# A change to a kernel

A Trainium2 kernel in raw Bass. Each change is traced through the code before it is run; then its result is given, and at the end why.

## The inputs

From the reference program:

~~~python
kernel_name = 'mk_seq_preln_d1_jaxref_r4_bfeaa9'
_drawn_inputs = setup_inputs
def setup_inputs(seed: int=0):
    np.random.seed(seed)
    _w = jnp.asarray
    def _L0_attn_setup():
        import jax, jax.numpy as jnp
        import numpy as np
        from jax import lax
        DIM = 256
        B, N = (4, 1024)
        def _rmsnorm(x, gamma):
            scale = jnp.asarray(x.shape[-1], x.dtype) ** 0.5
            norm = jnp.sqrt(jnp.sum(x * x, axis=-1, keepdims=True))
            return x / jnp.maximum(norm, 1e-12) * scale * gamma
        key = jax.random.key(seed)
        k1, k2 = jax.random.split(key)
        x = jax.random.normal(k1, (B, N, DIM), dtype=jnp.float32)
        w_qkva = jax.random.normal(k2, (3 * DIM, DIM), dtype=jnp.float32) * DIM ** (-0.5)
        gamma = jnp.ones((DIM,), dtype=jnp.float32)
        return {'x': x, 'w_qkva': w_qkva, 'gamma': gamma}
    _L0_attn_in = _L0_attn_setup()
    def _L0_ffn_setup():
        import jax, jax.numpy as jnp
        import numpy as np
        D_MODEL = 256
        HIDDEN = 1024
        NUM_ROUTED = 7
        TOP_K = 2
        def _swiglu(x_flat, wg, wu, wd):
            g = jnp.einsum('nd,edh->enh', x_flat, wg)
            u = jnp.einsum('nd,edh->enh', x_flat, wu)
            h = jax.nn.silu(g) * u
            return jnp.einsum('enh,ehd->end', h, wd)
        key = jax.random.key(seed)
        ks = jax.random.split(key, 8)
        s = 0.02
        return {'x': jax.random.normal(ks[0], (4, 512, D_MODEL), jnp.float32), 'router_w': jax.random.normal(ks[1], (NUM_ROUTED, D_MODEL), jnp.float32) * s, 'w_gate': jax.random.normal(ks[2], (NUM_ROUTED, D_MODEL, HIDDEN), jnp.float32) * s, 'w_up': jax.random.normal(ks[3], (NUM_ROUTED, D_MODEL, HIDDEN), jnp.float32) * s, 'w_down': jax.random.normal(ks[4], (NUM_ROUTED, HIDDEN, D_MODEL), jnp.float32) * s, 'sw_gate': jax.random.normal(ks[5], (1, D_MODEL, HIDDEN), jnp.float32) * s, 'sw_up': jax.random.normal(ks[6], (1, D_MODEL, HIDDEN), jnp.float32) * s, 'sw_down': jax.random.normal(ks[7], (1, HIDDEN, D_MODEL), jnp.float32) * s}
    _L0_ffn_in = _L0_ffn_setup()
    _d = {'L0_attn_x': _L0_attn_in['x'], 'L0_attn_w_qkva': _L0_attn_in['w_qkva'], 'L0_attn_gamma': _L0_attn_in['gamma'], 'L0_ffn_router_w': _L0_ffn_in['router_w'], 'L0_ffn_w_gate': _L0_ffn_in['w_gate'], 'L0_ffn_w_up': _L0_ffn_in['w_up'], 'L0_ffn_w_down': _L0_ffn_in['w_down'], 'L0_ffn_sw_gate': _L0_ffn_in['sw_gate'], 'L0_ffn_sw_up': _L0_ffn_in['sw_up'], 'L0_ffn_sw_down': _L0_ffn_in['sw_down']}
    _x0 = _d['L0_attn_x']
    _d['L0_attn_x'] = jax.random.normal(jax.random.fold_in(jax.random.key(seed), 1), (4, 1024, 256), dtype=_x0.dtype)
    del _x0
    return _d
def setup_inputs(seed=0):
    import zlib
    import numpy as np
    out = dict(_drawn_inputs(seed))
    spreads = {'L0_attn_gamma': (1.0, 0.2)}
    factors = {'L0_ffn_router_w': 4.691,
     'L0_ffn_w_gate': 3.991,
     'L0_ffn_w_up': 3.944,
     'L0_ffn_w_down': 3.948,
     'L0_ffn_sw_gate': 2.85,
     'L0_ffn_sw_up': 2.817,
     'L0_ffn_sw_down': 2.818}
    for name, (base, spread) in spreads.items():
        noise = np.random.default_rng([zlib.crc32(name.encode()), seed]).standard_normal(out[name].shape)
        drawn = base * np.exp(spread * noise) if base else spread * noise
        out[name] = jnp.asarray(drawn.astype(out[name].dtype))
    for name, factor in factors.items():
        out[name] = (out[name] * factor).astype(out[name].dtype)
    return out
~~~

## The kernel

This version passes the check below. Parts that the changes do not touch are left out, as marked.

~~~python
from contextlib import ExitStack
import concourse.bass as bass
from concourse import mybir
F32 = mybir.dt.float32
F32R = mybir.dt.float32r
I32 = mybir.dt.int32
ALU = mybir.AluOpType
ACT = mybir.ActivationFunctionType
AX_X = mybir.AxisListType.X
P = 128
SLOT = 256
EPS = 1e-5
TINY2 = 1e-24
LOWEST = -3.0e38
def preln_scan_moe_kernel(nc, x, w_qkva, gamma, router_w, w_gate, w_up, w_down,
                          sw_gate, sw_up, sw_down, out):
    B, S, D = x.shape
    E, _, H = w_gate.shape
    N = B * S
    TILES = N // P
    CH = 512
    CT = CH // P
    NC = N // CH
    KD = D // P
    JH = H // P
    EP = 8
    TOP = 2
    ST = SLOT // P
    SHARED = N // SLOT
    SA = SHARED // 2
    SBN = SHARED - SA
# ... lines 32 to 38 stand in the diff
    x_t = x.rearrange("b (k p) d -> p (b k) d", p=P)
# ... lines 40 to 46 stand in the diff
    def piece_of(dram, n, size, a):
        v = dram.rearrange("(s b j) (a c) -> s a j b c", b=size // BK, j=BK, a=NBK)
        return v[bass.ds(n, 1), a].rearrange("s j b c -> (s j) b c")
    def rows_of(dram, slot):
        return dram.rearrange("(s t p) d -> s p t d", p=P, t=ST)[bass.ds(slot, 1)].rearrange(
            "a p t d -> p (a t) d")
    with ExitStack() as ctx:
        base = [(nc.sbuf_base + 31) // 32 * 32]
        def place(name, shape, dtype=F32, at=None):
            free = 4
            for n in shape[1:]:
                free *= n
            if at is None:
                at = base[0]
                base[0] += (free + 31) // 32 * 32
            return nc.alloc_sbuf_tensor_at(name, shape, dtype, offset=at), at
        def sb(name, shape, dtype=F32, at=None):
            return place(name, shape, dtype, at)[0]
        resid = sb("resid", [P, TILES, D])
        raw = sb("raw", [P, 3, WPART])
        w_hi, w_lo, w_at = [], [], []
        for b in range(2):
            t, at = place(f"w_hi{b}", [P, 3, WPART], F32R)
# ... lines 70 to 72 left out
        h_hi, h_at = place("h_hi", [P, JH, SLOT], F32R)
        h_lo = sb("h_lo", [P, JH, SLOT], F32R)
        xs_hi, xs_at = place("xs_hi", [P, 2, KD, SLOT], F32R)
# ... lines 76 to 84 stand in the diff
        hT_lo = sb("hT_lo", [P, 2, KD, CH], F32R, at=hT_at + 8 * KD * CH)
        a_sb = sb("a_sb", [P, 2, KD, CH], at=h_at)
# ... lines 87 to 93 left out
        zT = [sb("zT", [P, KD, CH], at=xs_at)] * (TILES // CT - 3) + [
            sb("zT_5", [P, KD, CH], at=hT_at + 8 * KD * CH), sb("zT_6", [P, KD, CH], at=hT_at),
            sb("zT_7", [P, KD, CH], at=hT_at + 4 * KD * CH)]
# ... lines 97 to 108 stand in the diff
        rT = sb("rT", [P, KD, EP])
        g_nat = sb("g_nat", [KD, P])
# ... lines 111 to 135 left out
        mix_w = sb("mix_w", [P, TOP, TILES])
        n_slots = sb("n_slots", [P, EP])
# ... lines 138 to 144 stand in the diff
        ps = ctx.enter_context(nc.psum_tensor("ps", [P, 8, 512], F32))
        def sem(name):
            return ctx.enter_context(nc.semaphore(name))
# ... lines 148 to 150 left out
        consts = sem("consts")
# ... lines 152 to 172 left out
        z_ready = sem("z_ready")
        z_out = [sem(f"z_out{g}") for g in range(NC)]
        z_ld = sem("z_ld")
        zT_psum = sem("zT_psum")
# ... lines 177 to 190 stand in the diff
        x_split = sem("x_split")
        whi_ready = [sem(f"whi_ready{k}") for k in range(3)]
# ... lines 193 to 197 left out
        h_ready = sem("h_ready")
        down_psum = sem("down_psum")
        down_free = sem("down_free")
        y_out = [sem("y_out0"), sem("y_out1")]
        got_in = [sem(f"got_in{k}") for k in range(GR)]
        mixed = sem("mixed")
        outs = sem("outs")
        PARTS = (2, 1, 0)
# ... lines 206 to 213 stand in the diff
                    down.rearrange("(j p) d -> p j d", p=P))
        raw_v = [raw[:, 0, :].rearrange("p (k h) -> p k h", k=KD),
# ... lines 216 to 218 left out
        def _(sp):
            for g in range(NC):
                sp.dma_start(resid[:, g * CT:(g + 1) * CT, :], x_t[:, g * CT:(g + 1) * CT, :]
                             ).then_inc(x_in[g], 16)
                if g == 0:
                    sp.wait_ge(small_in, 48)
            def load_x(n, slot, dram, par):
                sp.wait_ge(xT_psum, n + 1)
                for a in range(NBK):
                    sp.dma_start(x_rows[a * BK:(a + 1) * BK, par, :, :], piece_of(dram, slot, SLOT, a)
                                 ).then_inc(x_ld[par], 16)
            for k, src in enumerate(raw_rows(sw_gate[0], sw_up[0], sw_down[0])):
                sp.dma_start(raw_v[k], src).then_inc(raw_in[k], 16)
            z_v = z_dram.rearrange("(g k p) d -> g p k d", p=P, k=CT)
# ... lines 233 to 246 stand in the diff
                if g >= 1:
                    sp.wait_ge(zT_ready, g)
                if g == NC - 2:
                    sp.wait_ge(q_psum, NC)
# ... lines 251 to 258 stand in the diff
            def load_w(sources, m):
                for k in (1, 0, 2):
                    sp.wait_ge(wlo_ready[k], m)
                    sp.dma_start(raw_v[k], sources[k]).then_inc(raw_in[k], 16)
            def load_expert(r, m):
                e = sp.value_load(owner[0:1, bass.ds(r, 1)], min_val=0, max_val=E - 1)
                def of(w):
                    return w[bass.ds(e, 1)].rearrange("a r c -> (a r) c")
                load_w(raw_rows(of(w_gate), of(w_up), of(w_down)), m)
            store_z(NC - 1)
            sp.wait_ge(z_out[NC - 1], 16)
            for u in range(2):
                load_x(2 + u, 2 + u, z_dram, u)
            sp.wait_ge(routed, 1)
            load_expert(0, 1)
# ... lines 274 to 287 stand in the diff
            def store(j):
                sp.wait_ge(mixed, j * (2 * TOP * ST) + 2 * TOP * ST)
                for half in range(2):
                    if half:
                        sp.wait_ge(down_free, j + (NB0 + 2))
# ... lines 293 to 308 stand in the diff
            def own(ins):
                made[0] += 1
                ins.then_inc(pool_step, 1)
            def step(ins):
                own(ins)
                pool.wait_ge(pool_step, made[0])
# ... lines 315 to 317 left out
            own(pool.memset(eps[:, :], EPS))
            own(pool.memset(power[:, :], -0.5))
# ... lines 320 to 331 stand in the diff
                ts = slice(g * CT, (g + 1) * CT)
                pool.wait_ge(mv1_ready, g + 1)
# ... lines 334 to 347 left out
            def split_lo(k, m, buf):
                pool.wait_ge(whi_ready[k], m + 1)
                pool.tensor_tensor(w_lo[buf][:, k, :], raw[:, k, :], w_hi[buf][:, k, :].bitcast(F32),
                                   ALU.subtract).then_inc(wlo_ready[k], 1)
# ... lines 352 to 354 left out
            for g in range(NC):
                if g >= 1:
                    scales2(g - 1)
                if g + 3 < NC:
                    scales1(g + 3)
# ... lines 360 to 396 stand in the diff
                    (w_nat[:, :, :], w_qkva.rearrange("(e p) d -> p e d", p=P)),
                    (g_nat[:, :], gamma.rearrange("(k p) -> k p", p=P)),
                    (r_nat[:, :], router_w))):
                act.dma_start(dst, src).then_inc(small_in, 16)
            def h_rows(g):
                act.wait_ge(scaled1, g + 1)
                for t in range(g * CT, (g + 1) * CT):
# ... lines 404 to 410 stand in the diff
                act.wait_ge(xT_psum, n + 3)
                act.activation(xs_hi[:, par, :, :], ps[:, 6, :].rearrange("p (k n) -> p k n", k=KD),
                               ACT.Copy).then_inc(xhi_ready, 1)
            def z_rows(g):
                act.wait_ge(scaled2, g + 1)
                for t in range(g * CT, (g + 1) * CT):
                    last = act.activation(z_all[:, t, :], resid[:, t, :], ACT.Identity,
                                          scale=scale2[:, t:t + 1], bias=bias2[:, t:t + 1])
                last.then_inc(z_ready, 1)
# ... lines 420 to 426 left out
            def zT_copy():
                act.wait_ge(zT_psum, 1)
                act.wait_ge(zT_ready, NC - 1)
                act.activation(zT[NC - 1][:, :, :], ps[:, 0:2, :], ACT.Copy).then_inc(zT_ready, 1)
            h_hi_part(0)
            h_rows(1)
            for g in range(NC):
# ... lines 434 to 436 left out
                at = 2 + 2 * (g % 2)
# ... lines 438 to 453 left out
            def round_w(k, buf, load, half):
                cols = slice(half * WPART // 2, (half + 1) * WPART // 2)
                if half == 0:
                    act.wait_ge(raw_in[k], load)
# ... lines 458 to 464 stand in the diff
                    act.wait_ge(gu_psum, q + 1)
                    act.activation(silu[:, par, :, :], ps[:, 2 * par:2 * par + 2, 0:SLOT], ACT.Silu
                                   ).then_inc(silu_ready, 1)
# ... lines 468 to 474 stand in the diff
                    if p == PAIRS - 2 and not last:
                        x_hi(n + 1, 1 - u)
                    if p in between:
                        between[p]()
                if gate_up is not None:
                    for k in (1, 0):
                        for half in range(2):
# ... lines 482 to 514 stand in the diff
            slot(NB0 + SBN - 2, 0)
# ... lines 516 to 522 stand in the diff
                last = pe.transpose(ps[:, 7, KD + k * E:KD + k * E + E],
                                    r_nat[:, :].rearrange("e (p k) -> e k p", k=KD)[:, k],
                                    ident[0:E, 0:E])
            last.then_inc(prep, 1)
            for part, bank in zip(PARTS, PART_BANKS):
                for k in range(KD):
                    for e in range(KD):
                        last = pe.transpose(ps[:, bank, k * D + e * P:k * D + (e + 1) * P],
                                            w_nat[:, part * KD + e, k * P:(k + 1) * P], ident[:, :])
                last.then_inc(prep, 1)
            def turn_h(g):
# ... lines 534 to 539 left out
                for kd in range(KD):
                    for k in range(CT):
                        last = pe.transpose(ps[:, bank + kd, k * P:(k + 1) * P],
                                            z_all[:, g * CT + k, kd * P:(kd + 1) * P], ident[:, :])
                last.then_inc(hT_psum, 1)
            def turn_last_z():
                pe.wait_ge(z_ready, NC)
# ... lines 547 to 551 left out
                last.then_inc(zT_psum, 1)
            def route(g, bank):
# ... lines 554 to 561 left out
                last.then_inc(lg_psum, 1)
            def project(g, part, bank, signal):
# ... lines 564 to 571 left out
                last.then_inc(signal, 1)
            def turn_back(g, bank):
# ... lines 574 to 581 left out
                last.then_inc(o_psum, 1)
# ... lines 583 to 614 left out
            def ranks():
                pe.wait_ge(hot, 1)
                flat = tmp[:, :, :].rearrange("p t e -> p (t e)")
# ... lines 618 to 623 stand in the diff
                    for k in range(2):
                        pe.wait_ge(wlo_ready[k], m + 1)
                hi, lo = w_hi[buf], w_lo[buf]
                for p in range(PAIRS):
                    q = n * PAIRS + p
                    pe.wait_ge(gated, q + 1)
                    for j in (2 * p, 2 * p + 1):
                        if j - 1 in between:
                            between[j - 1]()
                        for part in range(2):
                            o = ps[:, 2 * (p % 2) + j % 2, part * SLOT:(part + 1) * SLOT]
                            at = [kd * H + j * P for kd in range(KD)]
                            terms = [(w, xx, kd) for kd in range(KD)
                                     for w, xx in ((hi, xs_hi), (hi, xs_lo), (lo, xs_hi))]
                            for i, (w, xx, kd) in enumerate(terms):
                                last = pe.matmul(o, w[:, part, at[kd]:at[kd] + P], xx[:, u, kd, :],
                                                 start=i == 0, stop=i == len(terms) - 1)
                    last.then_inc(gu_psum, 1)
# ... lines 642 to 645 left out
                if down is None:
                    pe.wait_ge(down_free, n + 1)
                else:
                    pe.wait_ge(res_ready, NC)
                for p in range(PAIRS):
                    pe.wait_ge(h_ready, n * PAIRS + (p + 3))
                    for j in (2 * p, 2 * p + 1):
                        for t in range(ST):
                            terms = ((h_hi, hi), (h_hi, lo), (h_lo, hi))
                            for i, (hh, w) in enumerate(terms):
                                last = pe.matmul(ps[:, 4 + t, 0:D], hh[:, j, t * P:(t + 1) * P],
# ... lines 657 to 661 left out
                last.then_inc(down_psum, 1)
            for k in range(3):
                pe.wait_ge(wlo_ready[k], 1)
            slot(0, 0, 0, between={0: last_back, 2: lambda: last_routes(NC - 3),
# ... lines 666 to 674 stand in the diff
            slot(NB0, 0, 1, m=ROUTED + 1)
            slot(NB0 + 1, 1, 1)
            with pe.Fori(1, SBN // 2) as i:
                for u in range(2):
                    slot(i * 2 + (NB0 + u), u, 1)
# ... lines 680 to 693 stand in the diff
            def statistics(g, stats, mv, signal):
                if g >= 1:
                    dve.wait_ge(signal, g)
                for k in range(CT):
                    last = dve.bn_stats(stats[:, k, :], resid[:, g * CT + k, :])
                step(last)
                for k in range(CT):
                    last = dve.bn_aggr(mv[:, g * CT + k, :], stats[:, k, :])
                last.then_inc(signal, 1)
# ... lines 703 to 716 left out
            def residual(g, bank=6, stats=True):
# ... lines 718 to 720 left out
                dve.tensor_tensor(rows, back, rows, ALU.add).then_inc(res_ready, 1)
# ... lines 722 to 726 left out
            def turn_z(g):
                dve.wait_ge(z_ld, LD * (g + 1))
# ... lines 729 to 733 left out
                last.then_inc(zT_ready, 1)
# ... lines 735 to 739 left out
            def scan(g):
# ... lines 741 to 748 left out
                last.then_inc(y_ready, 1)
# ... lines 750 to 757 left out
            def turn_x(par, nth):
                dve.wait_ge(x_ld[par], nth)
# ... lines 760 to 763 left out
                last.then_inc(xT_psum, 1)
            def x_lo(n, par):
                dve.wait_ge(xhi_ready, n + 1)
                dve.tensor_tensor(xs_lo[:, par, :, :], ps[:, 6, :].rearrange("p (k n) -> p k n", k=KD),
                                  xs_hi[:, par, :, :].bitcast(F32), ALU.subtract).then_inc(x_split, 1)
            def prepare(nth, part):
                dve.wait_ge(prep, nth + 2)
# ... lines 771 to 774 left out
                dve.wait_ge(wT_made, nth + 1)
                dve.tensor_copy(wT_hi[:, part, :, :], wT_32[:, part, :, :]).then_inc(wT_rounded, 1)
                dve.wait_ge(wT_rounded, nth + 1)
# ... lines 778 to 809 left out
            def over_experts(a):
                return a.unsqueeze(2).broadcast_to([P, TILES, EP])
            desc = DESC.unsqueeze(1).broadcast_to([P, TILES, EP])
# ... lines 813 to 819 stand in the diff
                step(dve.tensor_tensor(tmp[:, :, :], tmp[:, :, :], desc, ALU.mult))
                step(dve.tensor_reduce(col[:, :], tmp[:, :, :], AX_X, ALU.max))
# ... lines 822 to 831 left out
            def rank():
# ... lines 833 to 846 left out
            def places():
# ... lines 848 to 851 left out
                step(dve.tensor_tensor(tmp[:, :, :], before, count[:, :, :].rearrange("p e t -> p t e"),
                                       ALU.add))
# ... lines 854 to 866 stand in the diff
                        r = u * 2 * ST + p
                        if k == 0:
                            dve.wait_ge(got_in[r], nth)
                        else:
                            dve.wait_ge(mixed, j * (2 * TOP * ST) + (p + 1))
                        t = place_of(j, p)
                        row = resid[:, bass.ds(t, 1), :]
                        dve.scalar_tensor_tensor(out=row, in0=got[:, r, k:k + 1, :],
                                                 scalar=mix_w[:, k, bass.ds(t, 1)], in1=row,
                                                 op0=ALU.mult, op1=ALU.add).then_inc(mixed, 1)
            def split_lo(k, m, buf):
                for half in range(2):
                    cols = slice(half * WPART // 2, (half + 1) * WPART // 2)
                    dve.wait_ge(whi_ready[k], m + 1)
# ... lines 881 to 898 stand in the diff
                        between[p]()
                    if p == PAIRS - 3 and nth is not None:
                        dve.wait_ge(x_split, n + 1)
                        turn_x(1 - u, nth)
                    if p == PAIRS - 2 and nth is not None:
                        x_lo(n + 1, 1 - u)
                if "down" in between:
                    between["down"]()
# ... lines 907 to 913 stand in the diff
                        dve.wait_ge(mixed, back * (4 * TOP * ST) + 2 * TOP * ST * (u + 1))
                    rows = resid[:, bass.ds(shared, ST), :]
                    dve.tensor_tensor(rows, ps[:, 4:6, 0:D], rows, ALU.add).then_inc(down_free, 1)
                    dve.wait_ge(down_free, n + 2)
            def choices():
                take_logits(NC - 1, 7)
                for k in range(TOP):
                    choose(k)
# ... lines 922 to 939 stand in the diff
            B0 = NB0 // 2
            slot(NB0 - 2, 0, LD * B0, up=ROUTED + 1)
            slot(NB0 - 1, 1, LD * (B0 + 1))
            dve.wait_ge(mix_ready, TOP)
            with dve.Fori(0, SBN // 2 - 1) as i:
                for u in range(2):
                    slot(i * 2 + (NB0 + u), u, i * LD + LD * (B0 + 1 + u),
                         shared=i * (2 * ST) + (TILES // 2 + u * ST), back=i)
            i = SBN // 2 - 1
            for u in range(2):
                slot(i * 2 + NB0 + u, u, None if u else LD * (B0 + 1 + i),
                     shared=i * 2 * ST + TILES // 2 + u * ST, back=i)
# ... lines 952 to 969 left out
~~~

## The check

Each version is built for the chip and then run in the instruction-level simulator with its race detector on. The run must end, and the outputs must be finite and agree with the reference within bounds. A version can fail by a data race, a semaphore race, a deadlock, NaN or inf, wrong values, a read of memory that it has not written, or a refusal by the build. The simulator fills memory that was never written with NaN and refuses most reads of bytes that still belong to an earlier tile. The race detector takes semaphore waits and drains, with what follows from them, as order. Queue order serves between TensorE's matmuls and transposes, except in the row-tile case below; on another engine it does not order a compute instruction's write after an earlier compute instruction's read, whatever the distance. It also counts as data races, when nothing orders them, two engines on one PSUM bank and 32-partition quadrant, reads included; two matmuls from different row tiles of one tiling mode into one bank and quadrant; and two Pool instructions in which different Q7 cores both read or both write the same 16 partitions, the cores being counted from each operand's start partition. A wait on an engine's compute instruction covers its earlier compute instructions. Most reads of SBUF or PSUM bytes last written under another tensor's name are refused, padding included.

## Change 1, to the kernel above

~~~diff
--- before.py
+++ after.py
@@ -32,7 +32,9 @@
     ROUTED = (TOP * N + E * (SLOT - 1)) // SLOT
     ROUTED += ROUTED % 2
     THR = N // SLOT
-    ZEROS = 8
+    COLS = ROUTED * ST
+    GT = 8
+    CHUNKS = TOP * TILES // GT
     PAIRS = JH // 2
     WPART = KD * H
     assert B == 4 and S == 2 * CH and KD == 2 and WPART == JH * D and SA % 2 == 0 and E < EP
@@ -40,7 +42,7 @@
     out_t = out.rearrange("b (k p) d -> p (b k) d", p=P)
     z_dram = nc.dram_tensor("z_rows", [N, D], F32).ap()
     sorted_dram = nc.dram_tensor("sorted_rows", [ROUTED * SLOT, D], F32).ap()
-    y_dram = nc.dram_tensor("expert_rows", [ROUTED * SLOT, D], F32).ap()
+    y_dram = nc.dram_tensor("expert_rows", [TOP * N + P, D], F32).ap()
     BK = 32
     NBK = P // BK
     LD = 16 * NBK
@@ -76,9 +78,10 @@
         xs_lo, xs_lo_at = place("xs_lo", [P, 2, KD, SLOT], F32R)
         sb("z_in_rest", [P, KD, SLOT])
         x_rows, rows_at = place("x_rows", [P, 2, SLOT // BK, KD * BK])
-        y_rows = sb("y_rows", [P, 2, ST, D])
+        y_rows, y_at = place("y_rows", [P, 2, ST, D])
         silu = sb("silu", [P, 2, 2, SLOT])
-        h32 = sb("h32", [P, 2, 2, SLOT])
+        x_stage = sb("x_stage", [P, 2, ST, D])
+        h32_early = sb("h32_early", [P, 2, 2, SLOT], at=y_at)
         z_all = sb("z_all", [P, TILES, D], at=w_at[1])
         hT_at = w_at[1] + 4 * TILES * D
         hT_hi = sb("hT_hi", [P, 2, KD, CH], F32R, at=hT_at)
@@ -97,12 +100,21 @@
         incl = sb("incl", [P, EP, TILES], at=hT_at + 8 * KD * CH)
         cmp = sb("cmp", [P, EP, THR], at=hT_at + 8 * KD * CH + 1024)
         owner_c = sb("owner_c", [1, ROUTED, E], at=hT_at + 8 * KD * CH + 2048)
+        hot_lo = sb("hot_lo", [P, 2, GT, P], F32R, at=w_at[1])
+        hot_val = sb("hot_val", [P, 2, GT, 2, P], F32R, at=w_at[1] + 8 * GT * P)
+        hot_hi = sb("hot_hi", [P, GT, COLS], at=w_at[1] + 24 * GT * P)
+        pos_lo = sb("pos_lo", [P, TOP, TILES], at=w_at[1] + 24 * GT * P + 4 * GT * COLS)
+        pos_hi = sb("pos_hi", [P, TOP, TILES], at=w_at[1] + 24 * GT * P + 4 * GT * COLS + 4 * TOP * TILES)
+        rows_f = sb("rows_f", [P, 2, COLS], at=w_at[1] + 24 * GT * P + 4 * GT * COLS + 8 * TOP * TILES)
+        assert 24 * GT * P + 4 * GT * COLS + 8 * TOP * TILES + 8 * COLS <= 4 * TILES * D and COLS <= P
         GR = 8
         got = sb("got", [P, GR, TOP, D], at=w_at[0])
         ident = sb("ident", [P, P])
         below = sb("below", [P, P])
         ones = sb("ones", [P, P])
-        zeros = sb("zeros", [P, D])
+        count_i = sb("count_i", [P, P + 1], I32, at=w_at[0])
+        count_f = sb("count_f", [P, P])
+        lane = sb("lane", [P, 1])
         eps = sb("eps", [P, CT])
         power = sb("power", [P, CT])
         r_nat = sb("r_nat", [E, D])
@@ -138,7 +150,9 @@
         s_incl = sb("s_incl", [P, EP])
         s_base = sb("s_base", [P, EP])
         pos_f = sb("pos_f", [P, TILES])
-        pos = sb("pos", [P, TOP, TILES], I32)
+        pos_i = sb("pos_i", [P, TILES], I32)
+        idx_x = sb("idx_x", [P, COLS], I32)
+        idx_y = sb("idx_y", [P, COLS], I32)
         owner_f = sb("owner_f", [1, ROUTED])
         owner = sb("owner", [1, ROUTED], I32)
         assert base[0] <= nc.sbuf_usable_end, base[0]
@@ -177,14 +191,18 @@
         zT_ready = sem("zT_ready")
         lg_psum = sem("lg_psum")
         lg_ready = sem("lg_ready")
-        zeros_made = sem("zeros_made")
-        zero_in = sem("zero_in")
+        hot_clear = sem("hot_clear")
+        hot_made = sem("hot_made")
+        hot_used = sem("hot_used")
+        listed = sem("listed")
         hot = sem("hot")
         pre_psum = sem("pre_psum")
         gap_ready = sem("gap_ready")
         mix_ready = sem("mix_ready")
         routed = sem("routed")
-        scat = sem("scat")
+        y_free = sem("y_free")
+        gath = [sem("gath0"), sem("gath1")]
+        x_put = [sem("x_put0"), sem("x_put1")]
         x_ld = [sem("x_ld0"), sem("x_ld1")]
         xT_psum = sem("xT_psum")
         xhi_ready = sem("xhi_ready")
@@ -206,8 +224,12 @@
         PART_BANKS = (0, 1, 6)
         WARM = 18
         NB0 = SA + ROUTED
+        LISTED = 2 + CHUNKS // 2
+        assert LISTED == SA - 2
         def place_of(j, p):
             return j * ST + (p % ST + p // ST * (TILES // 2))
+        def h32_of(par, early):
+            return h32_early[:, par, :, :] if early else ps[:, 7, :].rearrange("p (j n) -> p j n", j=2)
         block = ctx.enter_context(nc.Block())
         def raw_rows(gate, up, down):
             return (gate.rearrange("(p k) h -> p k h", p=P), up.rearrange("(p k) h -> p k h", p=P),
@@ -233,14 +255,6 @@
             def store_z(g):
                 sp.wait_ge(z_ready, g + 1)
                 sp.dma_start(z_v[g], z_all[:, g * CT:(g + 1) * CT, :]).then_inc(z_out[g], 16)
-            sp.wait_ge(zeros_made, 1)
-            def fill(z):
-                lo, hi = (ROUTED * ST * n // ZEROS for n in (z, z + 1))
-                sp.dma_start(sorted_dram[lo * P:hi * P].rearrange("(k p) d -> p k d", p=P),
-                             zeros[:, :].unsqueeze(1).broadcast_to([P, hi - lo, D])
-                             ).then_inc(zero_in, 16)
-            for z in range(ZEROS - (NC - 2)):
-                fill(z)
             for g in range(NC - 1):
                 store_z(g)
                 sp.wait_ge(z_out[g], 16)
@@ -251,8 +265,6 @@
                 for a in range(NBK):
                     sp.dma_start(z_in[g][a * BK:(a + 1) * BK, :, :], piece_of(z_dram, g, CH, a)
                                  ).then_inc(z_ld, 16)
-                if g < NC - 2:
-                    fill(ZEROS - (NC - 2) + g)
                 if g == 0:
                     for u in range(2):
                         load_x(u, u, z_dram, u)
@@ -274,14 +286,26 @@
             with sp.Fori(2, SA // 2) as i:
                 for u in range(2):
                     load_x(i * 2 + u, i * 2 + u, z_dram, u)
-            sp.wait_ge(scat, 16 * TOP * TILES)
+            def put_x(r, par, nth):
+                sp.wait_ge(gath[par], nth)
+                sp.dma_start(rows_of(sorted_dram, r), x_stage[:, par, :, :]).then_inc(x_put[par], 16)
+            def load_sorted(r, par, nth):
+                sp.wait_ge(x_put[par], nth)
+                for a in range(NBK):
+                    sp.dma_start(x_rows[a * BK:(a + 1) * BK, par, :, :], piece_of(sorted_dram, r, SLOT, a)
+                                 ).then_inc(x_ld[par], 16)
+            put_x(0, 0, 16 * ST)
             with sp.Fori(0, ROUTED // 2 - 1) as i:
-                for u in range(2):
-                    load_x(i * 2 + (SA + u), i * 2 + u, sorted_dram, u)
-                    load_expert(i * 2 + (u + 1), i * 2 + (u + 2))
-            load_x(NB0 - 2, ROUTED - 2, sorted_dram, 0)
+                load_sorted(i * 2, 0, i * 16 + 16)
+                put_x(i * 2 + 1, 1, i * (16 * ST) + 16 * ST)
+                load_expert(i * 2 + 1, i * 2 + 2)
+                load_sorted(i * 2 + 1, 1, i * 16 + 16)
+                put_x(i * 2 + 2, 0, i * (16 * ST) + 32 * ST)
+                load_expert(i * 2 + 2, i * 2 + 3)
+            load_sorted(ROUTED - 2, 0, 8 * ROUTED)
+            put_x(ROUTED - 1, 1, 8 * ST * ROUTED)
             load_expert(ROUTED - 1, ROUTED)
-            load_x(NB0 - 1, ROUTED - 1, sorted_dram, 1)
+            load_sorted(ROUTED - 1, 1, 8 * ROUTED)
             load_w(raw_rows(sw_gate[0], sw_up[0], sw_down[0]), ROUTED + 1)
             for u in range(2):
                 load_x(NB0 + u, SA + u, z_dram, u)
@@ -293,16 +317,24 @@
                     t0 = j * ST + half * (TILES // 2)
                     sp.dma_start(out_t[:, bass.ds(t0, ST), :], resid[:, bass.ds(t0, ST), :]
                                  ).then_inc(outs, 16)
+            y_of = y_dram[0:TOP * N].rearrange("(k t p) d -> t p k d", k=TOP, p=P)
+            def load_got(j, u):
+                for p in range(2 * ST):
+                    r = u * 2 * ST + p
+                    sp.dma_start(got[:, r, :, :], y_of[bass.ds(place_of(j, p), 1)].rearrange(
+                        "a p k d -> p (a k) d")).then_inc(got_in[r], 16)
+            for u in range(2):
+                sp.wait_ge(y_out[u], 16 * ST * (ROUTED // 2))
+            for u in range(2):
+                load_got(u, u)
             with sp.Fori(0, SBN // 2 - 1) as i:
                 for u in range(2):
                     load_x(i * 2 + (NB0 + 2 + u), i * 2 + (SA + 2 + u), z_dram, u)
                     store(i * 2 + u)
+                    load_got(i * 2 + (2 + u), u)
             for u in range(2):
                 store(SBN - 2 + u)
             sp.wait_ge(outs, 2 * 16 * SBN)
-            for u in range(2):
-                sp.wait_ge(y_out[u], 16 + 16 * (ROUTED // 2))
-            sp.wait_ge(zero_in, 16 * ZEROS)
         @block.gpsimd
         def _(pool):
             made = [0]
@@ -320,12 +352,16 @@
             own(pool.iota(iota_i[:, 0:EP], pattern=[[-1, EP]], base=EP, channel_multiplier=0))
             own(pool.iota(iota_i[:, EP:48], pattern=[[1, 48 - EP]], base=0, channel_multiplier=0))
             own(pool.iota(iota_i[:, 48:64], pattern=[[SLOT, 16]], base=0, channel_multiplier=0))
+            own(pool.iota(count_i[:, 0:P], pattern=[[1, P]], base=0, channel_multiplier=0))
+            own(pool.iota(count_i[:, P:P + 1], pattern=[[1, 1]], base=0, channel_multiplier=1))
             pool.wait_ge(pool_step, made[0])
             pool.affine_select(out=ident[:, :], in_=ident[:, :], compare_op=ALU.not_equal, fill=1.0,
                                base=0, pattern=[[-1, P]], channel_multiplier=1).then_inc(consts, 1)
             pool.affine_select(out=below[:, :], in_=below[:, :], compare_op=ALU.is_gt, fill=0.0,
                                base=0, pattern=[[1, P]], channel_multiplier=-1).then_inc(consts, 1)
             pool.tensor_copy(iota_f[:, :], iota_i[:, :]).then_inc(consts, 1)
+            pool.tensor_copy(count_f[:, :], count_i[:, 0:P]).then_inc(consts, 1)
+            pool.tensor_copy(lane[:, :], count_i[:, P:P + 1]).then_inc(consts, 1)
             def inv_sqrt(out, a):
                 step(pool.tensor_tensor(out, a, power[:, :], ALU.pow))
             def scales1(g):
@@ -360,37 +396,44 @@
                 if 4 <= g < 7:
                     split_lo(g - 4, 0, 0)
             scales2(NC - 1)
-            pool.wait_ge(z_ready, NC)
-            pool.wait_ge(zero_in, ZEROS * 16)
-            pool.wait_ge(routed, 1)
-            for t in range(TILES):
-                for k in range(TOP):
+            for g in range(NC):
+                pool.wait_ge(z_out[g], 16)
+            pool.wait_ge(zT_psum, 1)
+            pool.memset(hot_val[:, :, :, :, :].bitcast(F32), 0.0).then_inc(hot_clear, 1)
+            def gather_x(r, par, put):
+                pool.wait_ge(xT_psum, SA + r + 1)
+                if put is not None:
+                    pool.wait_ge(x_put[par], put)
+                for t in range(ST):
                     pool.indirect_dma_start(
-                        sorted_dram, bass.IndirectOffsetOnAxis(ap=pos[:, k, t:t + 1], axis=0),
-                        z_all[:, t, :], None, bounds_check=ROUTED * SLOT - 1).then_inc(scat, 16)
+                        x_stage[:, par, t, :], None, z_dram,
+                        bass.IndirectOffsetOnAxis(ap=idx_x[:, r * ST + t:r * ST + t + 1], axis=0),
+                        bounds_check=N - 1).then_inc(gath[par], 16)
+            def scatter_y(r, par):
+                if r >= 1:
+                    pool.wait_ge(y_out[1 - par], 16 * ST * ((r - 1) // 2 + 1))
+                    pool.sem_inc(y_free, 1)
+                pool.wait_ge(down_free, SA + r + 2)
+                for t in range(ST):
+                    pool.indirect_dma_start(
+                        y_dram, bass.IndirectOffsetOnAxis(ap=idx_y[:, r * ST + t:r * ST + t + 1], axis=0),
+                        y_rows[:, par, t, :], None, bounds_check=TOP * N + P - 1).then_inc(y_out[par], 16)
+            pool.wait_ge(listed, 1)
+            gather_x(0, 0, None)
+            gather_x(1, 1, None)
             split_lo(0, 1, 1)
+            gather_x(2, 0, 16)
             split_lo(2, 1, 1)
             split_lo(0, 2, 0)
-            with pool.Fori(0, ROUTED // 2 - 1) as i:
-                for u in range(2):
-                    split_lo(2, i * 2 + (u + 2), u)
-                    split_lo(0, i * 2 + (u + 3), 1 - u)
-            split_lo(2, ROUTED, 0)
-            split_lo(0, ROUTED + 1, 1)
-            split_lo(2, ROUTED + 1, 1)
-            for u in range(2):
-                pool.wait_ge(y_out[u], 16 + 16 * (ROUTED // 2))
-            for i in range(TILES // GR):
-                for r in range(GR):
-                    t = place_of(i * 2 + r // (2 * ST), r % (2 * ST))
-                    if i:
-                        j = (i - 1) * 2 + r // (2 * ST)
-                        pool.wait_ge(mixed, 2 * TOP * ST * j + 2 * ST + r % (2 * ST) + 1)
-                    for k in range(TOP):
-                        pool.indirect_dma_start(
-                            got[:, r, k, :], None, y_dram,
-                            bass.IndirectOffsetOnAxis(ap=pos[:, k, t:t + 1], axis=0),
-                            bounds_check=ROUTED * SLOT - 1).then_inc(got_in[r], 16)
+            for r in range(ROUTED):
+                if r >= 1:
+                    scatter_y(r - 1, (r - 1) % 2)
+                split_lo(2, r + 2, r % 2)
+                if r + 3 < ROUTED:
+                    gather_x(r + 3, (r + 3) % 2, 16 * ((r + 1) // 2 + 1))
+                if r + 3 <= ROUTED + 1:
+                    split_lo(0, r + 3, 1 - r % 2)
+            scatter_y(ROUTED - 1, (ROUTED - 1) % 2)
         @block.scalar
         def _(act):
             for k, (dst, src) in enumerate((
@@ -404,7 +447,7 @@
                     last = act.activation(z_all[:, t, :], resid[:, t, :], ACT.Identity,
                                           scale=scale1[:, t:t + 1], bias=bias1[:, t:t + 1])
                 last.then_inc(h_ready1, 1)
-            act.wait_ge(consts, 3)
+            act.wait_ge(consts, 5)
             act.activation(warmed[:, :], ones[:, 0:1], ACT.Sigmoid)
             h_rows(0)
             def x_hi(n, par):
@@ -458,7 +501,7 @@
                 ins = act.activation(w_hi[buf][:, k, cols], raw[:, k, cols], ACT.Copy)
                 if half:
                     ins.then_inc(whi_ready[k], 1)
-            def slot(n, u, r=None, down=None, gate_up=None, last=False, between=()):
+            def slot(n, u, r=None, down=None, gate_up=None, last=False, early=False, between=()):
                 for p in range(PAIRS):
                     q = n * PAIRS + p
                     par = p % 2
@@ -468,7 +511,7 @@
                     act.wait_ge(gated, q + 3)
                     if p == 0:
                         act.wait_ge(down_psum, n + 1)
-                    act.activation(h_hi[:, 2 * p:2 * p + 2, :], h32[:, par, :, :], ACT.Copy
+                    act.activation(h_hi[:, 2 * p:2 * p + 2, :], h32_of(par, early), ACT.Copy
                                    ).then_inc(hhi_ready, 1)
                     if p < 2 and down is not None:
                         round_w(2, u, down, p)
@@ -482,33 +525,28 @@
                             round_w(k, 1 - u, gate_up, half)
                 if r is not None:
                     act.wait_ge(down_psum, n + 2)
-                    act.wait_ge(y_out[u], r)
+                    act.wait_ge(y_free, r)
                     act.activation(y_rows[:, u, :, :], ps[:, 4:6, 0:D], ACT.Copy
                                    ).then_inc(down_free, 1)
-                    act.wait_ge(down_free, n + 2)
-                    act.dma_start(rows_of(y_dram, n - SA), y_rows[:, u, :, :]).then_inc(y_out[u], 16)
-            slot(0, 0, between={1: lambda: z_rows(NC - 1), 2: zT_copy})
-            slot(1, 1)
+            slot(0, 0, early=True, between={1: lambda: z_rows(NC - 1), 2: zT_copy})
+            slot(1, 1, early=True)
             act.wait_ge(gap_ready, 1)
             act.activation(mix_w[:, 0, :], gap[:, :], ACT.Sigmoid).then_inc(mix_ready, 1)
             act.activation(mix_w[:, 1, :], gap[:, :], ACT.Sigmoid, scale=-1.0).then_inc(mix_ready, 1)
-            with act.Fori(1, SA // 2 - 1) as i:
-                for u in range(2):
-                    slot(i * 2 + u, u)
-            slot(SA - 2, 0)
-            act.wait_ge(scat, 16 * TOP * TILES)
+            for n in range(2, LISTED):
+                slot(n, n % 2, early=True)
             def first_weights(k):
+                act.wait_ge(hot_used, CHUNKS)
                 for half in range(2):
                     round_w(k, 1, 32, half)
-            slot(SA - 1, 1, gate_up=48, between={0: lambda: first_weights(1), 1: lambda: first_weights(0),
-                                                 3: lambda: first_weights(2)})
+            slot(LISTED, 0, early=True, between={2: lambda: first_weights(1), 3: lambda: first_weights(0)})
+            slot(SA - 1, 1, gate_up=48, between={0: lambda: first_weights(2)})
             with act.Fori(0, ROUTED // 2 - 1) as i:
                 for u in range(2):
-                    slot(i * 2 + (SA + u), u, r=i * 16 + 16, down=i * 32 + (48 + 16 * u),
+                    slot(i * 2 + (SA + u), u, r=i * 2 + (1 + u), down=i * 32 + (48 + 16 * u),
                          gate_up=i * 32 + (64 + 16 * u))
-            y_last = 16 * (ROUTED // 2)
-            slot(NB0 - 2, 0, r=y_last, down=16 * (ROUTED + 1), gate_up=16 * (ROUTED + 2))
-            slot(NB0 - 1, 1, r=y_last, down=16 * (ROUTED + 2))
+            slot(NB0 - 2, 0, r=ROUTED - 1, down=16 * (ROUTED + 1), gate_up=16 * (ROUTED + 2))
+            slot(NB0 - 1, 1, r=ROUTED, down=16 * (ROUTED + 2))
             with act.Fori(0, SBN // 2 - 1) as i:
                 for u in range(2):
                     slot(i * 2 + (NB0 + u), u)
@@ -516,7 +554,7 @@
             slot(NB0 + SBN - 1, 1, last=True)
         @block.tensor
         def _(pe):
-            pe.wait_ge(consts, 3)
+            pe.wait_ge(consts, 5)
             pe.wait_ge(small_in, 48)
             pe.transpose(ps[:, 7, 0:KD], g_nat[:, :], ident[0:KD, 0:KD])
             for k in range(KD):
@@ -618,6 +656,13 @@
                 pe.matmul(ps[:, 7, 0:TILES * EP], below[:, :], flat, start=True, stop=True)
                 pe.matmul(ps[:, 7, TILES * EP:2 * TILES * EP], ones[:, :], flat, start=True, stop=True
                           ).then_inc(pre_psum, 1)
+            def list_part(c):
+                pe.wait_ge(hot_made, c + 1)
+                for i in range(GT):
+                    last = pe.matmul(ps[:, 7, 0:2 * P], hot_lo[:, c % 2, i, :],
+                                     hot_val[:, c % 2, i, :, :].rearrange("p v c -> p (v c)"),
+                                     start=c == 0 and i == 0, stop=c == CHUNKS - 1 and i == GT - 1)
+                last.then_inc(hot_used, 1)
             def slot(n, u, buf, m=None, between=(), down=None):
                 pe.wait_ge(x_split, n + 1)
                 if m is not None:
@@ -666,9 +711,12 @@
                                    6: lambda: last_routes(NC - 2), JH - 1: turn_last_z},
                  down=lambda: last_routes(NC - 1))
             slot(1, 1, 0, between={1: ranks})
-            with pe.Fori(1, SA // 2) as i:
-                for u in range(2):
-                    slot(i * 2 + u, u, 0)
+            slot(2, 0, 0)
+            for n in range(3, SA):
+                c = 2 * (n - 3)
+                at = (0, 2) if n == LISTED else (1, 5)
+                slot(n, n % 2, 0, between={} if c >= CHUNKS else {
+                    at[0]: lambda c=c: list_part(c), at[1]: lambda c=c: list_part(c + 1)})
             with pe.Fori(0, ROUTED // 2) as i:
                 slot(i * 2 + SA, 0, 1, m=i * 2 + 1)
                 slot(i * 2 + (SA + 1), 1, 0, m=i * 2 + 2)
@@ -680,14 +728,13 @@
         @block.vector
         def _(dve):
             for s, n in ((xT_psum, 2), (gated, 2), (h_ready, 2), (down_psum, 1), (down_free, 1),
-                         (y_out[0], 16), (y_out[1], 16)):
+                         (y_free, 2)):
                 dve.sem_inc(s, n)
             made = [0]
             def step(ins):
                 made[0] += 1
                 ins.then_inc(dve_step, 1)
                 dve.wait_ge(dve_step, made[0])
-            dve.memset(zeros[:, :], 0.0).then_inc(zeros_made, 1)
             dve.memset(logits[:, :, E:EP], LOWEST)
             dve.memset(keep[:, :, 1:TILES], 1.0)
             step(dve.memset(keep[:, :, 0:1], 0.0))
@@ -813,7 +860,7 @@
             def choose(k):
                 if k == 0:
                     dve.wait_ge(lg_ready, NC)
-                    dve.wait_ge(consts, 3)
+                    dve.wait_ge(consts, 5)
                 step(dve.tensor_reduce(top[:, k, :], logits[:, :, :], AX_X, ALU.max))
                 step(dve.tensor_tensor(tmp[:, :, :], logits[:, :, :], over_experts(top[:, k, :]),
                                        ALU.is_equal))
@@ -854,13 +901,52 @@
                 for k in range(TOP):
                     step(dve.tensor_tensor(first[:, k, :, :], first[:, k, :, :], tmp[:, :, :], ALU.mult))
                     step(dve.tensor_reduce(pos_f[:, :], first[:, k, :, :], AX_X, ALU.add))
-                    step(dve.tensor_copy(pos[:, k, :], pos_f[:, :]))
+                    step(dve.tensor_scalar(pos_hi[:, k, :], pos_f[:, :], 1.0 / P, 0.5 / P - 0.5,
+                                           ALU.mult, ALU.add))
+                    step(dve.tensor_copy(pos_i[:, :], pos_hi[:, k, :]))
+                    step(dve.tensor_copy(pos_hi[:, k, :], pos_i[:, :]))
+                    step(dve.scalar_tensor_tensor(out=pos_lo[:, k, :], in0=pos_hi[:, k, :], scalar=-float(P),
+                                                  in1=pos_f[:, :], op0=ALU.mult, op1=ALU.add))
                 step(dve.tensor_tensor(owner_c[:, :, :],
                                        s_incl[0:1, 0:E].unsqueeze(1).broadcast_to([1, ROUTED, E]),
                                        SLOTS.unsqueeze(2).broadcast_to([1, ROUTED, E]), ALU.is_le))
                 step(dve.tensor_reduce(owner_f[:, :], owner_c[:, :, :], AX_X, ALU.add))
                 step(dve.tensor_scalar(owner_f[:, :], owner_f[:, :], float(E - 1), None, ALU.min))
                 dve.tensor_copy(owner[:, :], owner_f[:, :]).then_inc(routed, 1)
+            def wide(a, n):
+                return a.unsqueeze(2).broadcast_to([P, GT, n])
+            def counts(n):
+                return count_f[:, 0:n].unsqueeze(1).broadcast_to([P, GT, n])
+            def hot_rows(c):
+                k, t0 = c // (TILES // GT), c % (TILES // GT) * GT
+                if c == 0:
+                    dve.wait_ge(hot_clear, 1)
+                if c >= 2:
+                    dve.wait_ge(hot_used, c - 1)
+                step(dve.tensor_tensor(hot_lo[:, c % 2, :, :], counts(P), wide(pos_lo[:, k, t0:t0 + GT], P),
+                                       ALU.is_equal))
+            def hot_cols(c):
+                k, t0 = c // (TILES // GT), c % (TILES // GT) * GT
+                step(dve.tensor_tensor(hot_hi[:, :, :], counts(COLS), wide(pos_hi[:, k, t0:t0 + GT], COLS),
+                                       ALU.is_equal))
+                step(dve.tensor_scalar(hot_val[:, c % 2, :, 0, 0:COLS], hot_hi[:, :, :], lane[:, 0:1], None,
+                                       ALU.mult))
+                step(dve.tensor_tensor(hot_val[:, c % 2, :, 1, 0:COLS], hot_hi[:, :, :],
+                                       wide(count_f[:, k * TILES + t0 + 1:k * TILES + t0 + GT + 1], COLS),
+                                       ALU.mult))
+                dve.sem_inc(hot_made, 1)
+            def take_lists():
+                dve.wait_ge(hot_used, CHUNKS)
+                step(dve.tensor_scalar(rows_f[:, 0, :], ps[:, 7, P:P + COLS], float(P), -float(P),
+                                       ALU.mult, ALU.add))
+                step(dve.tensor_tensor(rows_f[:, 0, :], ps[:, 7, 0:COLS], rows_f[:, 0, :], ALU.add))
+                step(dve.tensor_scalar(rows_f[:, 1, :], rows_f[:, 0, :], float(N), -float(N), ALU.is_ge, ALU.mult))
+                step(dve.tensor_tensor(rows_f[:, 1, :], rows_f[:, 1, :], rows_f[:, 0, :], ALU.add))
+                step(dve.tensor_scalar(rows_f[:, 1, :], rows_f[:, 1, :], 0.0, None, ALU.max))
+                step(dve.tensor_copy(idx_x[:, :], rows_f[:, 1, :]))
+                step(dve.tensor_scalar(rows_f[:, 1, :], rows_f[:, 0, :], 0.0, float(TOP * N + P), ALU.is_lt, ALU.mult))
+                step(dve.tensor_tensor(rows_f[:, 0, :], rows_f[:, 0, :], rows_f[:, 1, :], ALU.add))
+                dve.tensor_copy(idx_y[:, :], rows_f[:, 0, :]).then_inc(listed, 1)
             def mix(j, u, nth):
                 for k in range(TOP):
                     for p in range(2 * ST):
@@ -881,18 +967,18 @@
                     ins = dve.tensor_tensor(w_lo[buf][:, k, cols], raw[:, k, cols],
                                             w_hi[buf][:, k, cols].bitcast(F32), ALU.subtract)
                 ins.then_inc(wlo_ready[k], 1)
-            def slot(n, u, nth, up=None, shared=None, back=None, between=()):
+            def slot(n, u, nth, up=None, shared=None, back=None, early=False, between=()):
                 for p in range(PAIRS):
                     q = n * PAIRS + p
                     par = p % 2
                     dve.wait_ge(silu_ready, q + 1)
-                    dve.wait_ge(h_ready, q + 1)
-                    dve.tensor_tensor(h32[:, par, :, :], ps[:, 2 * par:2 * par + 2, SLOT:2 * SLOT],
+                    dve.wait_ge(h_ready, q + (1 if early else 2))
+                    dve.tensor_tensor(h32_of(par, early), ps[:, 2 * par:2 * par + 2, SLOT:2 * SLOT],
                                       silu[:, par, :, :], ALU.mult).then_inc(gated, 1)
                     if ("gated", p) in between:
                         between["gated", p]()
                     dve.wait_ge(hhi_ready, q + 1)
-                    dve.tensor_tensor(h_lo[:, 2 * p:2 * p + 2, :], h32[:, par, :, :],
+                    dve.tensor_tensor(h_lo[:, 2 * p:2 * p + 2, :], h32_of(par, early),
                                       h_hi[:, 2 * p:2 * p + 2, :].bitcast(F32), ALU.subtract
                                       ).then_inc(h_ready, 1)
                     if p in between:
@@ -907,7 +993,7 @@
                 if up is not None:
                     split_lo(1, up, 1 - u)
                 if back is not None:
-                    mix(back * 2 + u, u, back * (16 * TOP) + 16 * TOP)
+                    mix(back * 2 + u, u, back * 16 + 16)
                 if shared is not None:
                     dve.wait_ge(down_psum, n + 2)
                     if back is not None:
@@ -922,18 +1008,18 @@
             def logits_and_z():
                 take_logits(NC - 3, 7)
                 turn_z(NC - 2)
-            slot(0, 0, LD, shared=0, between={
+            slot(0, 0, LD, shared=0, early=True, between={
                 ("gated", 0): lambda: statistics2(NC - 1), 1: logits_and_z,
                 2: lambda: take_logits(NC - 2, 7), "down": choices})
-            slot(1, 1, 2 * LD, shared=ST, between={0: rank, "down": places})
-            with dve.Fori(1, SA // 2 - 1) as i:
-                for u in range(2):
-                    slot(i * 2 + u, u, i * LD + LD * (1 + u), shared=i * (2 * ST) + u * ST)
+            slot(1, 1, 2 * LD, shared=ST, early=True, between={0: rank, "down": places})
             R0 = SA // 2
-            slot(SA - 2, 0, R0 * LD, shared=(SA - 2) * ST)
-            dve.wait_ge(scat, 16 * TOP * TILES)
-            slot(SA - 1, 1, (R0 + 1) * LD, up=2, shared=(SA - 1) * ST,
-                 between={1: lambda: split_lo(1, 1, 1)})
+            for n in range(2, LISTED):
+                c = 2 * (n - 2)
+                slot(n, n % 2, LD * (n // 2 + 1 + n % 2), shared=n * ST, early=True,
+                     between={0: lambda c=c: hot_rows(c),
+                              "down": lambda c=c: (hot_cols(c), hot_rows(c + 1), hot_cols(c + 1))})
+            slot(LISTED, 0, R0 * LD, up=1, shared=LISTED * ST, early=True, between={1: take_lists})
+            slot(SA - 1, 1, (R0 + 1) * LD, up=2, shared=(SA - 1) * ST)
             with dve.Fori(0, ROUTED // 2 - 1) as i:
                 for u in range(2):
                     slot(i * 2 + (SA + u), u, i * LD + LD * (R0 + 1 + u), up=i * 2 + (3 + u))
~~~

### Trace

1. Hunks in order.
   - Constants: COLS, GT, CHUNKS. y_dram shrinks to TOP*N+P rows.
   - h32 is split: `h32_early` over y_rows, and PSUM bank 7. x_stage is new.
   - hot_*, pos_*, rows_f lie over z_all. count_i lies at w_at[0].
   - zeros, pos and the fill go. idx_x, idx_y and new semaphores come.
   - SP: put_x, load_sorted, load_got.
   - Pool: gather_x, scatter_y, an unrolled loop.
   - ACT, PE, DVE: slots 2 to 5 (on PE 2 to 7) unrolled, with list building in bank 7.

2. Sizes. N=4096, TILES=32, SA=SBN=8. ROUTED=9977//256=38, already even. COLS=76, CHUNKS=8, LISTED=6=SA-2, NB0=46. The byte assert is 24576+2432+512+608=28128 <= 32768. Permanent growth: minus 1024 and 256, plus 512, 32, 128, 320, 320, so 32 bytes. x_stage equals h32 at 4096. The total cannot be formed, but growth is tiny.

3. Does the overlay on z_all meet a live reader? pos_lo to rows_f occupy 27008 to 28128, tiles 26 and 27, which are group 6. DVE writes pos in slot 1, after `turn_z(NC - 2)` waited `z_ld` 7*LD; SP issued that load after `sp.wait_ge(z_out[g], 16)`. ACT's z_rows(7) starts at 28672, above. hot_lo, hot_val and hot_hi follow `hot_clear`, which Pool gives after all z_out and `zT_psum`. Those waits cover both readers.

4. List pipeline. DVE builds chunks 0,1 in slot 2, 2,3 in slot 3, up to 6,7 in slot 5. PE uses 0,1 in slot 3 up to 6,7 in slot 6. DVE's hot_rows(2) in slot 3 after p=0 waits hot_used 1, from list_part(0) before j=2. PE can get there, since pair 1 needs only `gated` 14, pairs up to q=11, and hot_made 1 came in slot 2. hot_rows(3) needs hot_used 2, before j=6, and DVE has gated all pairs by then. Chunk 7 waits hot_used 6, list_part(5) in slot 5. The last, list_part(7), precedes j=3 of slot 6; take_lists follows p=1. No cycle.

5. Bank 7 accumulation has one `start` at c=0,i=0 and one `stop`. The Trainium skill's PSUM page says first_mm clears only its own bank's bits; the other slot matmuls go to banks 0 to 5. Earlier bank 7 readers (logits, rank prefix) are DVE's, before hot_made. take_lists waits all eight hot_used.

6. Values. Position = 128*hi+lo, where hi comes from (pos+0.5)/128-0.5 converted to int: pos 128 gives 0.504 and 127 gives 0.496, so round to nearest yields the floor. The Trainium skill does not say how the conversion rounds; truncation would give lo=128. The form is exact for rounding. Sums: lane + 128*(tile+1) - 128 = 128*(k*32+t)+lane. Empty: -128. idx_x subtracts 4096 for k=1 and clamps empty to 0. idx_y sends empty to -128+8320=8192, a row load_got never reads. Integers up to 127 and one-hots need few mantissa bits.

7. Operands. hot_val columns 76 to 127 are zeroed by `pool.memset(hot_val...bitcast(F32), 0.0)`, so PE reads nothing unwritten. A builder check on how a float32r operand was produced cannot be excluded. take_lists has one PSUM input per op. Pool touches no PSUM.

8. h32 in bank 7, single-buffered, from slot 7. DVE writes after `h_ready` q+2 (2 preset), so the previous pair's h_lo is done, and after hhi_ready of that pair, so ACT has read. ACT reads after `gated`; DVE rereads after hhi_ready. DVE and ACT never overlap in the bank. ACT and DVE agree on `early` for slots 0 to 6.

9. y_rows over h32_early: ACT's first y write in slot 8 waits `down_psum`, which follows PE's `h_ready` waits past slot 6. Unseen names at rows_at may reach y_rows; those lines are left out.

10. Gathers. gather_x(0) needs xT_psum 9, turns x0 to x6, then gath[0]=32, put, x_put[0]=16, load_sorted. Although load_sorted lost its xT_psum wait, the gather's wait carries the reuse of x_rows. Middle: gather_x(4) waits x_put[0] 32, puts 0 and 2. Last: put_x(37) wants 8*2*38=608=19*32; load_sorted(36) wants 304=19*16.

11. Could Pool's in-order waits lock? gather_x(2) waits x8 turned in slot 7 p=1; its load needs only gather 0. split_lo(2,2,0) needs raw_in[2] 48, whose load needs wlo_ready[2] 2, given by split_lo(2,1,1) earlier. At r=0, split_lo(0,3,1) needs load_expert(2,3): put_x(2) has gather 2 and the wlo_ready values are 3. ACT rounds before its y copy, so scatter_y(0), with down_free 10, comes after. ACT slot 10 wants y_free 3, given at scatter_y(1) once scatter 0 landed. The tail emits split_lo(2,38,0), (0,39,1), (2,39,1). It all advances.

12. Weights. first_weights waits hot_used 8 before writing w_hi[1]. w_lo[1][:,0] covers hot_hi, pos and rows_f, but Pool waits `listed`. DVE's own w_lo[1][:,1] comes after step waits. count_i in w_hi[0]: ACT waits `consts` 5 before rounding there; any other early name at that address is left out.

13. Scatter. Is there a write conflict? Two DMAs per slot may both write row 8192, with no wait between them, when both halves have empty positions. The DMA page wants unique indices within one DMA and says one duplicate lands; that row is never read, so the result survives. Slots are ordered by `y_out[1 - par]`. Whether the detector resolves a scatter to actual rows is not shown; if it does, this is a DRAM write pair without order. It remains the chief doubt.

14. got. SP waits both y_out at 608, which follows down_free of slot 45, hence PE's last read of w_hi[0] (slot 45 uses buf 0). One DMA per row gives 16, matching `back * 16 + 16`. Reuse follows store(j), which waits mixed 8j+8. Slot 48's load_got(2) follows store(0), which depends on slot 46 only. x48 and x49 are issued before they are needed.

15. y rows k*4096+t*128+p match step 6. Removed zero fill: every sorted row is now written by put_x with a real row, so no NaN.

16. Weighing: waits, counts and values close. The riskiest new access is the overlay of hot tables on z_all and w[1], closed by `hot_clear`, `hot_used` and `listed`. The remaining doubts are the shared row 8192 (B), the memset of float32r (H) and unseen overlays. A pass is forecast.

Verdict before the run: it passes the check (chance of passing: 66 in 100).

### Result

The version failed with a data race.

~~~text
RaceCondition: Single-core race (core 0)
WRITE(expert_rows) without proper synchronization with prior op WRITE(expert_rows) that updates y_out0 to 464, but this WRITE only waited on y_out0 >= 448. Both are SDMA packets (numbered per (queue, engine) ring, over the whole run, in the order their producers registered them): prior is packets on SWDGE queue 0 (qPoolDynamic) engines 8,9,10,11,12,13,14,15 (#120 on engine 0); current is packets on SWDGE queue 0 (qPoolDynamic) engines 0,1,2,3,4,5,6,7,8,9,10,11,12,13,14,15 (#121 on engine 0): the two DMAs spray these bytes over their engines differently (or the simulator does not know which eng [cut]
Prior Instruction I-1477 :  PL DMACopy out=[dt.float32@expert_rows_set:[[256, 8320], [1, 256]]] in=[dt.float32@y_rows_61_set:[[1024, 128], [1, 256]], dt.int32@idx_y_132_set+56:[[76, 128], [1, 1]], R[Pool_val_8319_1475]] queue=qPoolDynamic mode=Copy oob_is_err=True cce_op=AluOpType.bypass single_packet=False ant_dge_precooked=False  update:S[y_out0]+=16
Current Instruction I-1480 :  PL DMACopy out=[dt.float32@expert_rows_set:[[256, 8320], [1, 256]]] in=[dt.float32@y_rows_61_set+256:[[1024, 128], [1, 256]], dt.int32@idx_y_132_set+57:[[76, 128], [1, 1]], R[Pool_val_8319_1478]] queue=qPoolDynamic mode=Copy oob_is_err=True cce_op=AluOpType.bypass single_packet=False ant_dge_precooked=False  update:S[y_out0]+=16
~~~

## Trying a fix

Step 13 found it. In scatter_y, I-1477 (idx_y column 56: r = 28, t = 0) raises y_out0 to 464; I-1480 (column 57, t = 1) writes row 8192 of expert_rows too, having waited only for 448. The second scatter must wait for the first.

~~~diff
--- before.py
+++ after.py
@@ -416,4 +416,6 @@
                 pool.wait_ge(down_free, SA + r + 2)
                 for t in range(ST):
+                    if t:
+                        pool.wait_ge(y_out[par], 16 * (ST * (r // 2) + t))
                     pool.indirect_dma_start(
                         y_dram, bass.IndirectOffsetOnAxis(ap=idx_y[:, r * ST + t:r * ST + t + 1], axis=0),
~~~

For r = 28 the added wait is 16 * (28 + 1) = 464, the full count of the prior write; each slot's first scatter already follows the previous slot. The awaited DMA is already issued, so no cycle forms and no later count moves. Repeated row 8192 inside one DMA was not refused for the prior, which spans engines 8 to 15. What remains is a second fault in later, unreached slots or in load_got. Chance of passing: 80 in 100.

The patched version passed the check.

The run confirms that the added wait closes the race between a slot's two scatters; it was not run on a chip. The patch cures that fault but gives up the overlap of the two scatters in all 38 slots, including slots whose halves share no row. Row 8192 is still repeated inside one DMA. The check let that pass. Giving each of a slot's 256 positions its own spare row in `take_lists` should remove both the repeats and the need for the added wait, since the slots are already ordered. `y_dram` would need 256 rows past `TOP * N`, and it has only `P`, which is 128. The try says that the prior spans engines 8 to 15, but the message names there only the prior's packets that meet the current DMA. By the DMA page a DMA over 128 partitions runs on 16 engines.

## Why change 1 failed

The deciding rule is the check's: two unordered writes to the same DRAM bytes are a data race, even if nothing reads them. The Trainium skill's DMA page agrees that a queue does not order two DMAs. Every real position has a row of its own, so the row for empty positions is the only one that both halves can write. Before the change each expert slot stored its rows of `y_dram` by a plain DMA into its own 256 rows, so no row was shared.

On a chip (not run) the values would likely be unharmed: these are plain copies, and `y_of = y_dram[0:TOP * N]` never reads row 8192. Only the checker objects.

The trace in hindsight. Step 13 found the place and called it the chief doubt. That nobody reads the row keeps the result, as the step says, but it does not order the two writes. The step answered a two-DMA question with the rule about duplicates inside one DMA, and left open whether the detector resolves rows.

The printed code answers that. The old kernel issued its scatters into `sorted_dram` back to back, all on `scat`, and passed, so an indirect write was not counted as the whole tensor. Either row resolution or no check at all remained, and only the former fits the stated rule on unordered accesses.

"May" was too weak as well. There are 38 * 256 = 9728 positions and 8192 real rows, so 1536 empties. If no slot had empties in both halves, seven expert tails of at most 128 empties could hold only 896, so some slot has them in both halves for any input. This takes each expert to start on a fresh slot, as the formula for `ROUTED` and the one `owner` per slot imply; part of the code that places the rows is left out. Step 16 was false in saying that the waits close, since none stood between a slot's two scatters. It also ranked a certain collision below the overlays, whose waits held in the patched version's run.

To carry over. When a scatter parks unused entries on a dummy row, count whether two unordered DMAs can both reach that row; in this check the write pair fails even if nothing reads it.
